# A change to a kernel

A Trainium2 kernel in raw Bass for eight cores. Each change is traced through the code before it is run; then its result is given, and at the end why.

## The inputs

From the reference program:

~~~python
kernel_name = 'mk_vit_tower_d1_tok_img768_r4_8f8e4e'
~~~

The reference program's inputs, by name, type and shape, before any split over the cores:

~~~text
x: float32 [64, 3, 224, 224]
L0_tok_W: float32 [192, 768]
L0_tok_b: float32 [192]
L0_attn_qkv_w: float32 [576, 192]
L0_attn_proj_w: float32 [192, 192]
L0_attn_proj_b: float32 [192]
L0_attn_rpe_w: float32 [16, 8]
L0_ffn_w_fc_sh: float32 [192, 192]
L0_ffn_w_proj_sh: float32 [192, 192]
L0_ffn_w1: float32 [8, 192, 192]
L0_ffn_w2: float32 [8, 192, 192]
L0_ffn_router_w: float32 [8, 192]
L0_ffn_balance_bias: float32 [8]
~~~

## The kernel

This version passes the check below. Parts that the changes do not touch are left out, as marked.

~~~python
import numpy as np
import concourse.bass as bass
from concourse import mybir
from concourse.alu_op_type import AluOpType as ALU
from contextlib import ExitStack
CORES = 8
IMAGES, CHANNELS, SIDE = 64, 3, 224
GRID = 14
PATCH = SIDE // GRID
TOKENS = GRID * GRID
C = 192
HEADS = 12
HD = C // HEADS
EXPERTS = 8
EPS = 1e-5
PAIRS = IMAGES // 2 // CORES
HALF = TOKENS // 2
TILES = 4
PT = 2 * TOKENS
KX = CHANNELS * PATCH * PATCH // 128
CLO = 128
CHI = C - CLO
CD = C + CHI
SLOT = 32
GROUPS = HEADS // 4
NEAR = 3
VD = C + HEADS * NEAR
HID = (EXPERTS + 1) * C
HT = (HID + 127) // 128
RT = EXPERTS * C // 128
SHARED = HT - RT
SHARED_ORDER = [*reversed(range(RT, HT))]
LAST_ROWS = HID - 128 * (HT - 1)
UNITS = 2 * HEADS // 2
OGROUPS = 2 * GROUPS
PROB_BUFS = 2
# ... lines 37 to 39 left out
ALL_UNITS = PAIRS * UNITS
HEADS_IN_ALL = 2 * ALL_UNITS
SCORES, PROBT, OUT = 3, 3, 4
# ... lines 43 to 66 stand in the diff
    at = np.stack(np.meshgrid(np.arange(GRID), np.arange(GRID), indexing="ij"), -1).reshape(-1, 2).astype(np.float64)
    far = np.round(np.sqrt(((at[:, None] - at[None]) ** 2).sum(-1)))
# ... lines 69 to 77 left out
def planned(table, S):
    return [(f, n) for f in reversed(range(PAIRS)) for n in table.get(S - UNITS * (f + 1), ())]
def qk_due(S):
    if S == 0:
        return [(0, GROUPS - 1)]
    return [((S - at) // UNITS + 1, g) for g, at in enumerate(QK_AT)
            if (S - at) % UNITS == 0 and 1 <= (S - at) // UNITS + 1 < PAIRS]
def tiles_due(S, part):
# ... lines 86 to 97 stand in the diff
def shared_by_parts(S, part):
    uses = [(("fc", f, i), True, True) for f, i in tiles_due(S, part)]
    uses += [(("y", f, group, b), not second, second) for f, group, b, second in chunks_due(S, part)]
    if (S, part) in PATCHES_AT:
# ... lines 102 to 104 left out
def ring_uses(S, part):
    p, s = divmod(S, UNITS)
    f, q = p - 1, p + 1
    keys = []
    if 0 <= f < PAIRS:
# ... lines 110 to 116 stand in the diff
            keys.append(("v", p, 1))
        if q < PAIRS and s == XT_AT:
# ... lines 119 to 123 left out
def bank_plan():
    bank_of, before, last = {}, {}, {}
# ... lines 126 to 141 left out
    for S in range(SLOTS):
# ... lines 143 to 149 left out
                if closes:
                    closed[bank_of[key]] = count
# ... lines 152 to 158 stand in the diff
    return next(group for group, tiles in enumerate(PASS_TILES) if SHARED + i in tiles)
def vit_kernel(nc, a, out):
# ... lines 161 to 166 left out
    with ctx:
        def sb(name, shape, dt=f32):
            return ctx.enter_context(nc.sbuf_tensor(name, shape, dt))
# ... lines 170 to 178 left out
        w_fc = sb("w_fc", [128, 2, 2, HT * 128], f32r)
        w_out = sb("w_out", [128, HT, C])
        b_rt = sb("b_rt", [HALF, TILES, EXPERTS])
        masks = sb("masks", [HALF, 2, NEAR, TOKENS], mybir.dt.uint8)
# ... lines 183 to 195 stand in the diff
        xt = sb("xt", [128, 3, PT], f32r)
        x2t = sb("x2t", [128, 3, PT], f32r)
# ... lines 198 to 204 left out
        inv_sum = sb("inv_sum", [HALF, TILES, HEADS])
# ... lines 206 to 216 left out
        late_gates = sb("late_gates", [128, RT - EARLY_GATES, PT])
        hid = sb("hid", [128, RT + SHARED, PT])
        high = sb("high", [128, PT], f32r)
# ... lines 220 to 233 stand in the diff
        q_high = k[:, 1]
        bank = [ctx.enter_context(nc.psum_tensor(f"bank{i}", [128, 512], f32)) for i in range(8)]
        def at(*use):
            return bank[BANK_OF[use]]
# ... lines 238 to 240 left out
        masks_ready, fc_high_ready, fc_low_ready = sem("masks_ready"), sem("fc_high_ready"), sem("fc_low_ready")
        warm_in, constants_set = sem("warm_in"), sem("constants_set")
        weights_split, qk_w_split, qk_w_ready, bias_w_ready, bias_w_in = (
# ... lines 244 to 252 stand in the diff
        scores_ready, biased, max_ready, probs_ready = (
            sem("scores_ready"), sem("biased"), sem("max_ready"), sem("probs_ready"))
# ... lines 255 to 257 left out
        inv_ready, inv_wide_in, inv_spread, o_normed = sem("inv_ready"), sem("inv_wide_in"), sem("inv_spread"), sem("o_normed")
        proj_ready, h2_ready = sem("proj_ready"), sem("h2_ready")
        x2t_ready, x2t_high_in, x2t_in, logits_in, logits_ready, exp_ready = (
            sem("x2t_ready"), sem("x2t_high_in"), sem("x2t_in"), sem("logits_in"), sem("logits_ready"), sem("exp_ready"))
        routing = sem("routing")
        comb_ready, combt_ready, combt_in = sem("comb_ready"), sem("combt_ready"), sem("combt_in")
# ... lines 264 to 266 left out
        fc_ready, r_ready, squared, hid_by_pool, hid_by_vector = (
# ... lines 268 to 287 left out
        def emptied(engine, use):
# ... lines 289 to 319 left out
            elif by_vector(*n):
                engine.wait_ge(hid_by_vector, RT * n[0] + n[1] + 1 - relus(n[0], n[1] + 1))
            else:
                engine.wait_ge(r_ready, relus(n[0], n[1] + 1))
        def hidden_done(engine, n):
            f, i = divmod(n, RT)
            if by_vector(f, i):
                engine.wait_ge(hid_by_vector, n + 1 - relus(f, i + 1))
            else:
                engine.wait_ge(hid_by_pool, relus(f, i + 1))
        def hid_free(engine, f, group):
            if f:
                engine.wait_ge(y_ready, PASSES * (f - 1) + 2 * group + 2)
        def rows_of(j):
            return 128 if j < HT - 1 else LAST_ROWS
        block = ctx.enter_context(nc.Block())
        @block.sync
        def _(sp):
# ... lines 338 to 353 left out
            sp.wait_ge(bias_w_ready, 2)
            load(late_loads, late_w_in)
            for q in range(2, PAIRS):
                load_x(q)
            def load_gates(f):
                sp.wait_ge(combt_in, f + 1)
                if f:
                    sp.wait_ge(hid_by_pool, RT * f)
                def rows_from(e, rows):
                    return comb_t[e:128:EXPERTS, :].unsqueeze(1).to_broadcast([COPIES, rows // COPIES, PT])
                for n in range(EXPERTS // 2):
                    e, i = 2 * n, 3 * n
                    sp.dma_start(gates(i), rows_from(e, 128)).then_inc(gates_in[n], 16)
                    sp.dma_start(gates(i + 1)[0:64], rows_from(e, 64)).then_inc(gates_in[n], 16)
                    sp.dma_start(gates(i + 1)[64:128], rows_from(e + 1, 64)).then_inc(gates_in[n], 16)
                    sp.dma_start(gates(i + 2), rows_from(e + 1, 128)).then_inc(gates_in[n], 16)
# ... lines 370 to 378 left out
            sp.wait_ge(y_stored, 2 * 16 * PAIRS)
        @block.gpsimd
        def _(pool):
            pool.memset(minus_half[:], -0.5).then_inc(constants_set, 1)
# ... lines 383 to 391 stand in the diff
                tiles = h[:, q, 2 * b:2 * b + 2, :]
                pool.tensor_tensor(tiles, tiles, b_tok[:].to_broadcast([HALF, 2, C]), ALU.add).then_inc(h_ready, 1)
            def proj_bias(q):
                pool.wait_ge(xn_ready[0], q + 1)
                pool.wait_ge(late_w_in, 16 * len(late_loads))
                pool.tensor_tensor(h[:, q], h[:, q], b_proj[:].to_broadcast([HALF, TILES, C]), ALU.add).then_inc(h_pb_ready, 1)
            def v_low(q, b):
                pool.wait_ge(v_high_in, 2 * q + b + 1)
                for e in range(4):
                    at = v[:, 2 * b:2 * b + 2, e::4, :]
# ... lines 402 to 406 left out
            def fc_low(j):
                cols = slice(j * 128, (j + 1) * 128)
                pool.wait_ge(fc_high_ready, j + 1)
                pool.tensor_tensor(w_fc[:, 1, :, cols], fc_raw[:, :, cols], plain(w_fc[:, 0, :, cols]),
                                   ALU.subtract).then_inc(fc_low_ready, 1)
            def shared_square(f, n):
# ... lines 413 to 424 stand in the diff
            def low_probs(U, jt):
# ... lines 426 to 428 left out
                if jt == 1:
                    pool.tensor_tensor(probs_th[:, U % 2, jt, :], probs_t[:, jt, :],
                                       one[:].to_broadcast([HALF, PT]), ALU.mult).then_inc(probs_high_ready, 1)
# ... lines 432 to 438 stand in the diff
            v_low(0, 0)
# ... lines 440 to 458 stand in the diff
                    token_bias(*H_RAW_AT[S])
                if p < PAIRS and s == V_AT[1]:
                    v_low(p, 1)
                if p < PAIRS and s == PROJ_BIAS_AT:
# ... lines 463 to 469 left out
        def _(act):
            def fc_high(j):
                cols = slice(j * 128, (j + 1) * 128)
                act.wait_ge(fc_w_in, 16)
                nc.scalar.copy(w_fc[:, 0, :, cols], fc_raw[:, :, cols]).then_inc(fc_high_ready, 1)
            def h_raw(q, b):
# ... lines 476 to 481 stand in the diff
                for c in range(2):
                    act.wait_ge(xt_ready, 2 * q + c + 1)
                    nc.scalar.copy(xt[:, 0, :] if c == 0 else high[:], at("xt", q, c)[:, 0:PT]).then_inc(xt_high_in, 1)
            def x2t_out(f):
                act.wait_ge(xt_in, 2 * min(f + 2, PAIRS))
                for c in range(2):
                    act.wait_ge(x2t_ready, 2 * f + c + 1)
                    nc.scalar.copy(x2t[:, 0, :] if c == 0 else high[:], at("x2t", f, c)[:, 0:PT]).then_inc(x2t_high_in, 1)
            def qk_high(q, g):
# ... lines 491 to 493 left out
                nc.scalar.activation(k[:, 0, g, :], at("qk", q, g, 1)[:, 0:PT], ACT.Identity,
                                     bias=k_far[:, 0:1]).then_inc(qk_high_in, 1)
# ... lines 496 to 507 left out
            def exponentials(U, e):
# ... lines 509 to 513 left out
                for half in range(2):
                    last = nc.scalar.activation(
                        probs[:, U % PROB_BUFS, e, half, :], scores[0:HALF, half * TOKENS:(half + 1) * TOKENS], ACT.Exp,
                        bias=neg_max[:, U % PROB_BUFS, e, half:half + 1],
                        accum_out=prob_sum[:, pair % 2, 2 * img + half, 2 * hp + e:2 * hp + e + 1])
                last.then_inc(probs_ready, 1)
            def inv_widened(f):
# ... lines 521 to 527 stand in the diff
                    if U >= 2:
                        act.wait_ge(pv_done, U - 1)
                    nc.scalar.copy(probs_th[:, U % 2, jt, :], bank[PROBT][0:HALF, 0:PT])
                if U >= 1:
                    act.wait_ge(probs_low_ready, 2 * (U - 1) + jt + 1)
                nc.scalar.copy(probs_t[:, jt, :], bank[PROBT][0:HALF, 0:PT]).then_inc(probst_in, 1)
            def o_out(U):
                pair, img, hp = unit(U)
                act.wait_ge(pv_done, U + 1)
                if pair:
                    act.wait_ge(proj_ready, 2 * pair)
                nc.scalar.copy(o[:, hp // 2, img * TOKENS:(img + 1) * TOKENS], bank[OUT][:, 0:TOKENS]).then_inc(o_in, 1)
            def shared_out(f):
                hid_free(act, f, 0)
                for n in range(SHARED):
                    rows = rows_of(SHARED_ORDER[n])
                    act.wait_ge(shared_ready, SHARED * f + n + 1)
                    if n == 0:
                        if f:
                            act.wait_ge(hid_by_pool, RT * f)
                        nc.scalar.copy(logits_t, at("shared", f, n)[LAST_ROWS:LAST_ROWS + EXPERTS, 0:PT]).then_inc(logits_in, 1)
                    nc.scalar.activation(hid[0:rows, RT + n, :], at("shared", f, n)[0:rows, 0:PT],
                                         ACT.Relu).then_inc(shared_relu, 1)
            def tile_out(f, i):
                if by_vector(f, i):
                    return
# ... lines 554 to 561 stand in the diff
            v_out(0, 0)
            for S in range(SLOTS):
                p, s = divmod(S, UNITS)
                f, q = p - 1, p + 1
# ... lines 566 to 581 stand in the diff
                    probst_out(S - 1, 1)
                if S in H_RAW_AT:
                    h_raw(*H_RAW_AT[S])
                if chain and s == X2T_AT:
# ... lines 586 to 595 stand in the diff
                        for gates_sem in gates_in:
                            act.wait_ge(gates_sem, 4 * 16 * f)
                    nc.scalar.copy(comb_t[:], at("combt", f)[:, 0:PT]).then_inc(combt_in, 1)
# ... lines 599 to 611 left out
        def _(dve):
# ... lines 613 to 627 left out
            def value_weights():
                for c in range(2):
                    dve.wait_ge(bias_w_ready, c + 1)
                    nc.vector.tensor_copy(w_vd_in[:, c, C:VD], at("bw", c)[:, 0:HEADS * NEAR]).then_inc(bias_w_in, 1)
# ... lines 632 to 634 left out
                nc.vector.tensor_tensor(w_vd[:, 1], w_vd_in, plain(w_vd[:, 0]), ALU.subtract).then_inc(bias_w_in, 1)
            def statistics(which, src, b):
# ... lines 637 to 666 stand in the diff
                return nc.vector.scalar_tensor_tensor(out=out_ap, in0=plain(high), scalar=low_rows[0:rows, which:which + 1],
                                                      in1=value, op0=ALU.mult, op1=ALU.add)
            def h_from(b):
                dve.wait_ge(tok_ready, 2 * b + 2)
                nc.vector.tensor_tensor(
                    h[:, 0, 2 * b:2 * b + 2, :], at("tok", 0, b)[0:HALF, 0:2 * C].rearrange("q (t c) -> q t c", t=2),
                    b_tok[:].to_broadcast([HALF, 2, C]), ALU.add).then_inc(first_h_ready, 1)
# ... lines 674 to 704 left out
            def row_max(U, e):
# ... lines 706 to 708 left out
                nc.vector.tensor_reduce(neg_max[:, U % PROB_BUFS, e, :],
                                        at("scores", 2 * U + e)[0:HALF, 0:PT].rearrange("q (i t) -> q i t", i=2), AX.X, ALU.max,
                                        negate=True).then_inc(max_ready, 1)
            def o_norm(f, g):
# ... lines 713 to 725 stand in the diff
                dve.wait_ge(x2t_high_in, 2 * f + 2)
                stack(x2t[:, 2, :], high[:], at("x2t", f, 1)[:, 0:PT], LOW_CHI).then_inc(x2t_in, 1)
# ... lines 728 to 761 left out
            def gated_square(f, i):
                value, tile = at("fc", f, i)[:, 0:PT], hid[:, i, :]
                dve.wait_ge(fc_ready, RT * f + i + 1)
                dve.wait_ge(gates_in[i // 3], 4 * 16 * (f + 1))
                hid_free(dve, f, group_of(i))
                nc.vector.scalar_tensor_tensor(out=tile, in0=value, scalar=0.0, in1=gates(i),
                                               op0=ALU.max, op1=ALU.mult).then_inc(gated_ready, 1)
                dve.wait_ge(gated_ready, RT * f + i + 1 - relus(f, i + 1))
                nc.vector.tensor_tensor(tile, value, tile, ALU.mult).then_inc(hid_by_vector, 1)
            def pass_added(f, group, b):
                rows = h[:, f, 2 * b:2 * b + 2, :]
                dve.wait_ge(y_ready, PASSES * f + 2 * group + b + 1)
                if group:
                    dve.wait_ge(y_in, PASSES * f + 2 * group + b - 1)
                last = group == len(PASS_TILES) - 1
                if last and f:
                    dve.wait_ge(y_stored, 2 * 16 * f)
                nc.vector.tensor_tensor(y[:, 2 * b:2 * b + 2, :] if last else rows,
                                        at("y", f, group, b)[0:HALF, 0:2 * C].rearrange("q (t c) -> q t c", t=2),
                                        rows, ALU.add).then_inc(y_in, 1)
            def last_y_out():
                f = PAIRS - 1
                dve.wait_ge(y_stored, 2 * 16 * f)
                for b in range(2):
                    dve.wait_ge(y_ready, PASSES * f + b + 1)
                    nc.vector.tensor_tensor(y[:, 2 * b:2 * b + 2, :],
                                            at("last y", b)[0:HALF, 0:2 * C].rearrange("q (t c) -> q t c", t=2),
                                            h[:, f, 2 * b:2 * b + 2, :], ALU.add).then_inc(y_in, 1)
# ... lines 790 to 793 left out
            statistics(0, h[:, 0], 0)
# ... lines 795 to 804 stand in the diff
            qk_low(0, 0)
            qk_weights(2)
            dve.wait_ge(masks_ready, 2)
            for S in range(SLOTS):
                p, s = divmod(S, UNITS)
                f, q = p - 1, p + 1
                chain = 0 <= f < PAIRS
# ... lines 812 to 814 left out
                if chain and s == INV_AT:
                    dve.wait_ge(probs_ready, 2 * UNITS * (f + 1))
                    nc.vector.reciprocal(inv_sum[:], prob_sum[:, f % 2]).then_inc(inv_ready, 1)
# ... lines 818 to 821 left out
                if chain and s == INV_AT + 1:
# ... lines 823 to 843 stand in the diff
                if chain and s == INV_LAST_AT + 1:
                    o_norm(f, 2)
                if q < PAIRS and s == LN1_AT:
# ... lines 847 to 855 stand in the diff
            last_y_out()
        @block.tensor
        def _(pe):
            def taken(*use):
                if BEFORE[use]:
                    emptied(pe, BEFORE[use])
                return at(*use)
            def bias_weights():
                pe.wait_ge(weights_split, 2)
                for c in range(2):
                    to = taken("bw", c)
# ... lines 867 to 884 left out
            def patch_products(q, t):
                pe.wait_ge(x_in[t], 16 * q + 16)
                to = taken("tok", q, t // 2) if t % 2 == 0 else at("tok", q, t // 2)
# ... lines 888 to 894 left out
            def qk_products(q, g):
                if g == 0:
                    pe.wait_ge(xt_in, 2 * q + 2)
                if q == 0:
                    pe.wait_ge(qk_w_ready, g + 1)
                for i in range(2):
                    cols = slice((i * GROUPS + g) * 128, (i * GROUPS + g + 1) * 128)
# ... lines 902 to 907 stand in the diff
                                    lambda n: xt[:, n, t * HALF:(t + 1) * HALF], True)
                last.then_inc(v_ready, 1)
            def scores(U, e):
                pair, img, hp = unit(U)
                to = taken("scores", 2 * U + e)
# ... lines 913 to 917 left out
                for half in range(2):
                    part = to[0:HALF, half * TOKENS:(half + 1) * TOKENS]
                    rows = slice(img * TOKENS + half * HALF, img * TOKENS + (half + 1) * HALF)
# ... lines 921 to 934 left out
            def values(U):
                pair, img, hp = unit(U)
                pe.wait_ge(probs_low_ready, 2 * U + 2)
                if hp == 0:
                    pe.wait_ge(v_in, 2 * pair + img + 1)
                to = taken("out", U // 2) if hp % 2 == 0 else at("out", U // 2)
                terms = [(e, jt, part) for e in range(2) for jt in range(2) for part in (probs_th, probs_tl)]
                for i, (e, jt, part) in enumerate(terms):
                    last = nc.tensor.matmul(to[:, 0:TOKENS], v[:, 2 * img + jt, 2 * hp + e, :],
                                            part[:, U % 2, jt, e * TOKENS:(e + 1) * TOKENS],
                                            start=hp % 2 == 0 and i == 0, stop=hp % 2 == 1 and i == len(terms) - 1)
                last.then_inc(pv_done, 1)
            def inverse_spread(f, g):
                pe.wait_ge(inv_wide_in, f + 1)
# ... lines 949 to 955 stand in the diff
                to = taken("proj", f, b)
# ... lines 957 to 971 left out
            def logits_transposed(f):
                pe.wait_ge(logits_in, f + 1)
                to = taken("logits", f)
                for t in range(TILES):
                    last = nc.tensor.matmul(to[0:HALF, t * EXPERTS:(t + 1) * EXPERTS],
                                            logits_t[:, t * HALF:(t + 1) * HALF],
                                            ident[LAST_ROWS:LAST_ROWS + EXPERTS, LAST_ROWS:LAST_ROWS + EXPERTS],
                                            start=True, stop=True)
                last.then_inc(logits_ready, 1)
# ... lines 981 to 989 left out
            def second_operands(f, n):
                shared = n < SHARED
                j = SHARED_ORDER[n] if shared else n - SHARED
                rows = rows_of(j)
                if shared:
                    pe.wait_ge(shared_hid, SHARED * f + n + 1)
                else:
                    hidden_done(pe, RT * f + j)
                return hid[0:rows, RT + n if shared else j, :], w_out[0:rows, j, :]
            def second_chunk(f, group, b, second):
                to = at("y", f, group, b) if second else taken("y", f, group, b)
                t = 2 * b + second
                for i, n in enumerate(PASS_TILES[group]):
                    tile, weights = second_operands(f, n)
                    last = nc.tensor.matmul(to[0:HALF, second * C:(second + 1) * C], tile[:, t * HALF:(t + 1) * HALF], weights,
# ... lines 1005 to 1023 stand in the diff
                f, q = p - 1, p + 1
                if 0 <= f < PAIRS:
                    if s == INV_AT:
# ... lines 1027 to 1032 left out
                    if s == X2T_AT:
                        pe.wait_ge(xn_ready[1], f + 1)
# ... lines 1035 to 1042 stand in the diff
                    v_products(p, 1)
                if q < PAIRS and s == XT_AT:
# ... lines 1045 to 1065 left out
            for S in range(SLOTS):
                if S + 1 < ALL_UNITS:
                    scores(S + 1, 0)
                if 0 <= S - 1 < ALL_UNITS:
# ... lines 1070 to 1075 stand in the diff
                    second_chunk(*chunk)
                if (S, 0) in PATCHES_AT:
                    patch_products(*PATCHES_AT[S, 0])
                if S + 1 < ALL_UNITS:
# ... lines 1080 to 1087 stand in the diff
                for chunk in chunks_due(S, 1):
# ... lines 1089 to 1096 stand in the diff
        return np.ascontiguousarray(np.stack([w[:CLO], np.concatenate([w[CLO:], w[CLO:]])], 1))
    r = {}
# ... lines 1099 to 1115 left out
    proj = np.zeros((GROUPS, 4, SLOT, C), f)
# ... lines 1117 to 1150 left out
~~~

## The check

Each version is built for the chip and then run in the instruction-level simulator with its race detector on. The run must end, and the outputs must be finite and agree with the reference within bounds. A version can fail by a data race, a semaphore race, a deadlock, NaN or inf, wrong values, a read of memory that it has not written, or a refusal by the build. The simulator fills memory that was never written with NaN and refuses most reads of bytes that still belong to an earlier tile.

## Change 1, to the kernel above

~~~diff
--- before.py
+++ after.py
@@ -43,24 +43,26 @@
 RING, WIDE_RING, WIDE_FROM = (5, 6, 7), (5, 6, 7, 2, 3, 4), ALL_UNITS + 3
 Y_LAST = (0, 1)
 VALUE_LAG = 2
-INV_AT, INV_LAST_AT, PROJ_AT, X2T_AT, HIDDEN_AT, LOGITS_AT, COMB_AT = 0, 1, 3, 5, 6, 7, 8
-TILES_AT = {(9, 0): (0,), (10, 0): (1, 2), (11, 0): (3, 4), (12, 0): (5,), (12, 1): (6,), (13, 0): (7,), (13, 1): (8,),
-            (14, 0): (9,), (15, 0): (10,), (16, 0): (11,)}
-GATING_LAG, SECOND_LAG = 2, 2
-VECTOR_TILES = (0, 2, 4, 6, 8, 9, 11)
+INV_AT, INV_LAST_AT, PROJ_AT, X2T_AT, HIDDEN_AT, LOGITS_AT, COMB_AT = 0, 1, 3, 4, 5, 6, 7
+TILES_AT = {(6, 0): (0,), (6, 1): (1,), (7, 0): (2, 3), (7, 1): (4,), (8, 0): (5,), (9, 0): (6, 7), (10, 0): (8,), (11, 0): (9,),
+            (12, 0): (10,), (12, 1): (11,)}
+SQUARED_AT = {7: (0, 1), 8: (2, 3, 4), 9: (5,), 10: (6, 7), 11: (8,), 12: (9,), 13: (10, 11)}
+GATED_AT = {9: (0, 1), 10: (2, 3), 11: (4, 5), 12: (6, 7), 13: (8,), 14: (9, 10), 15: (11,)}
+VECTOR_TILES = ((), (), (10, 11), (1, 3, 5, 7, 9, 10, 11))
 PASS_TILES = ((0, 1, 2, 3, 4), (5, 6, 7, 8), (9, 10, 11, 12, 13))
-CHUNKS_AT = {(14, 1): ((0, 0, 0),), (16, 0): ((0, 0, 1),), (16, 1): ((0, 1, 0),), (17, 0): ((0, 1, 1),),
-             (17, 1): ((1, 0, 0),), (18, 0): ((1, 0, 1),), (19, 0): ((1, 1, 0), (1, 1, 1)),
-             (19, 1): ((2, 0, 0),), (20, 0): ((2, 0, 1),), (20, 1): ((2, 1, 0),), (21, 0): ((2, 1, 1),)}
-ADDED_AT = {16: (0, 0), 17: (0, 1), 18: (1, 0), 19: (1, 1), 20: (2, 0), 21: (2, 1)}
+CHUNKS_AT = {(11, 0): ((0, 0, 0),), (12, 0): ((0, 0, 1),), (13, 0): ((0, 1, 0),), (13, 1): ((0, 1, 1),),
+             (14, 0): ((1, 0, 0), (1, 0, 1)), (14, 1): ((1, 1, 0),), (15, 0): ((1, 1, 1),),
+             (16, 0): ((2, 0, 0), (2, 0, 1)), (16, 1): ((2, 1, 0),), (17, 0): ((2, 1, 1),)}
+ADDED_FIRST_AT = {14: (0, 1)}
+ADDED_AT = {12: (0, 0), 14: (1, 0), 15: (1, 1), 16: (2, 0), 17: (2, 1)}
 PASSES = 2 * len(PASS_TILES)
-LAST_SECOND_AT = {11: (0, 1, 2), 12: (3, 4), 13: (5, 6), 14: (7, 8), 15: (9, 10), 16: (11, 12), 17: (13,)}
-SLOTS = PAIRS * UNITS + max(LAST_SECOND_AT) + 1
-LN1_AT, XN_AT, XT_AT, PROJ_BIAS_AT = 3, 6, 6, 5
+LAST_SECOND_AT = {8: (0, 1), 11: (2, 3), 12: (4, 5, 6), 13: (7, 8, 9), 14: (10, 11, 12, 13)}
+SLOTS = PAIRS * UNITS + 18
+LN1_AT, XN_AT, XT_AT, PROJ_BIAS_AT = 5, 6, 6, 6
 QK_AT, V_AT = (9, 10, 11), (8, 2)
-PATCHES_AT = {(0, 0): (1, 0), (1, 0): (1, 1), (1, 1): (1, 2), (2, 0): (1, 3), (3, 0): (2, 0), (3, 1): (2, 1), (4, 0): (2, 2),
-              (4, 1): (2, 3), (5, 1): (3, 0), (6, 0): (3, 1), (7, 0): (3, 2), (7, 1): (3, 3)}
-H_RAW_AT = {1: (1, 0), 2: (1, 1), 3: (2, 0), 4: (2, 1), 6: (3, 0), 7: (3, 1)}
+PATCHES_AT = {(0, 0): (1, 0), (1, 0): (1, 1), (2, 0): (1, 2), (3, 0): (1, 3), (4, 0): (2, 0), (5, 0): (2, 1), (6, 0): (2, 2),
+              (7, 0): (2, 3), (12, 0): (3, 0), (13, 0): (3, 1), (14, 0): (3, 2), (16, 0): (3, 3)}
+H_RAW_AT = {1: (1, 0), 3: (1, 1), 5: (2, 0), 7: (2, 1), 13: (3, 0), 16: (3, 1)}
 LOW_CHI, LOW_HD = range(2)
 def buckets():
     alpha, beta, gamma = 1.9, 3.8, 15.2
@@ -86,12 +88,14 @@
     return [(f, i) for f in reversed(range(PAIRS)) for i in TILES_AT.get((S - UNITS * (f + 1), part), ())]
 def all_tiles_due(S):
     return tiles_due(S, 0) + tiles_due(S, 1)
-def gating_due(S):
-    return [(f, i) for f, i in all_tiles_due(S - GATING_LAG) if f < PAIRS - 1] + [(f, i) for f, i in all_tiles_due(S) if f == PAIRS - 1]
+def squared_due(S):
+    return planned(SQUARED_AT, S)
+def gated_due(S):
+    return planned(GATED_AT, S)
 def chunks_due(S, part):
     return [(f, *chunk) for f in range(PAIRS - 1) for chunk in CHUNKS_AT.get((S - UNITS * (f + 1), part), ())]
-def added_due(S):
-    due = [(f, *ADDED_AT[S - UNITS * (f + 1)]) for f in range(PAIRS - 1) if S - UNITS * (f + 1) in ADDED_AT]
+def added_due(table, S):
+    due = [(f, *table[S - UNITS * (f + 1)]) for f in range(PAIRS - 1) if S - UNITS * (f + 1) in table]
     return due[0] if due else None
 def last_seconds_due(S):
     return [n for f, n in planned(LAST_SECOND_AT, S) if f == PAIRS - 1]
@@ -110,7 +114,7 @@
         chain = {(INV_AT, 1): [("inv", f, 0), ("inv", f, 1)], (INV_LAST_AT, 1): [("inv", f, 2)],
                  (PROJ_AT, 0): [("proj", f, 0)], (PROJ_AT, 1): [("proj", f, 1)],
                  (X2T_AT, 1): [("x2t", f, 0), ("x2t", f, 1)], (HIDDEN_AT, 1): [("shared", f, n) for n in range(SHARED)],
-                 (LOGITS_AT, 1): [("logits", f)], (COMB_AT, 1): [("combt", f)]}
+                 (LOGITS_AT, 0): [("logits", f)], (COMB_AT, 1): [("combt", f)]}
         keys += chain.get((s, part), [])
     if part:
         if p < PAIRS and s == V_AT[1]:
@@ -152,7 +156,7 @@
     return bank_of, before
 BANK_OF, BEFORE = bank_plan()
 def by_vector(f, i):
-    return f == PAIRS - 1 and i in VECTOR_TILES
+    return i in VECTOR_TILES[f]
 def relus(f, i):
     return sum(not by_vector(g, n) for g in range(f + 1) for n in range(i if g == f else RT))
 def group_of(i):
@@ -183,13 +187,15 @@
         ident = sb("ident", [128, 128])
         low_rows = sb("low_rows", [128, 2])
         expert_no = sb("expert_no", [HALF, TILES, EXPERTS])
-        minus_half = sb("minus_half", [HALF, TILES])
         one = sb("one", [HALF, 1])
         x = sb("x", [128, TILES, KX, HALF])
         h = sb("h", [HALF, PAIRS, TILES, C])
         stats = sb("stats", [HALF, 2, TILES, 6])
         moments = sb("moments", [HALF, 2, TILES, 2])
         var_eps = sb("var_eps", [HALF, 2, TILES])
+        minus_mean = sb("minus_mean", [HALF, 2, TILES])
+        neg_mean = sb("neg_mean", [HALF, 2, TILES])
+        minus_half = sb("minus_half", [HALF, TILES])
         rstd = sb("rstd", [HALF, 2, TILES])
         act_warm = sb("act_warm", [HALF, 1])
         xn = sb("xn", [HALF, TILES, CD])
@@ -220,14 +226,17 @@
         spacer = sb("spacer", [HALF, 1])
         probs = probs_rows[0:HALF]
         y = x[:].rearrange("q t k c -> q (t k c)")[0:HALF, 0:TILES * C].rearrange("q (t c) -> q t c", t=TILES)
-        inv_wide = x[:].rearrange("q t k c -> q (t k c)")[0:HALF, TILES * C:TILES * C + TILES * HEADS * SLOT].rearrange(
-            "q (t n d) -> q t n d", t=TILES, n=HEADS)
+        early_inv, late_inv = [ap.rearrange("q (t n d) -> q t n d", t=TILES, n=HEADS) for ap in (
+            hid[0:HALF].rearrange("q j t -> q (j t)")[:, 0:TILES * HEADS * SLOT],
+            x[:].rearrange("q t k c -> q (t k c)")[0:HALF, TILES * C:TILES * C + TILES * HEADS * SLOT])]
         early_gates = w_tok[:].rearrange("q k c -> q (k c)")[:, 0:EARLY_GATES * PT].rearrange("q (j t) -> q j t", j=EARLY_GATES)
         comb = xn[:].rearrange("q t c -> q (t c)")[:, 0:TILES * 128].rearrange("q (t a e) -> q t a e", t=TILES, e=EXPERTS)
         routes = b_tok[:].rearrange("q a c -> q (a c)")[:, 0:5 * TILES * EXPERTS].rearrange("q (a t e) -> q a t e", a=5, t=TILES)
         sig, hot = routes[:, 0:3], routes[:, 3:5]
         no_rows = v[0:1, 0].rearrange("q n c -> q (n c)")[:, SLOT:SLOT + 128]
         diff = v_raw[:, :, C:VD]
+        def inv_wide(f):
+            return late_inv if f else early_inv
         def gates(i):
             return early_gates[:, i] if i < EARLY_GATES else late_gates[:, i - EARLY_GATES]
         logits_t = late_gates[LAST_ROWS:LAST_ROWS + EXPERTS, 0, :]
@@ -244,9 +253,9 @@
             sem("weights_split"), sem("qk_w_split"), sem("qk_w_ready"), sem("bias_w_ready"), sem("bias_w_in"))
         tok_ready, first_h_ready, h_raw_in, h_ready, h_pb_ready = (
             sem("tok_ready"), sem("first_h_ready"), sem("h_raw_in"), sem("h_ready"), sem("h_pb_ready"))
-        stats_ready, moments_ready, var_ready, rstd_ready, xn_written, xn_ready = (
+        stats_ready, moments_ready, factors_in, rstd_ready, norm_ready, xn_written, xn_ready = (
             [sem(name + which) for which in ("_1", "_2")]
-            for name in ("stats_ready", "moments_ready", "var_ready", "rstd_ready", "xn_written", "xn_ready"))
+            for name in ("stats_ready", "moments_ready", "factors_in", "rstd_ready", "norm_ready", "xn_written", "xn_ready"))
         xt_ready, xt_high_in, xt_in = sem("xt_ready"), sem("xt_high_in"), sem("xt_in")
         qk_ready, qk_high_in, qk_in = sem("qk_ready"), sem("qk_high_in"), sem("qk_in")
         v_ready, v_raw_in, v_high_in, v_in = sem("v_ready"), sem("v_raw_in"), sem("v_high_in"), sem("v_in")
@@ -383,9 +392,11 @@
             pool.memset(one[:], 1.0).then_inc(constants_set, 1)
             pool.memset(v[:].bitcast(f32), 0.0).then_inc(constants_set, 1)
             pool.wait_ge(constants_set, 3)
-            def inverse_std(which, n):
-                pool.wait_ge(var_ready[which], n + 1)
+            def norm_factors(which, n):
+                pool.wait_ge(factors_in[which], 2 * n + 2)
                 pool.tensor_tensor(rstd[:, which], var_eps[:, which], minus_half[:], ALU.pow).then_inc(rstd_ready[which], 1)
+                pool.wait_ge(rstd_ready[which], n + 1)
+                pool.tensor_tensor(neg_mean[:, which], minus_mean[:, which], rstd[:, which], ALU.mult).then_inc(norm_ready[which], 1)
             def token_bias(q, b):
                 pool.wait_ge(h_raw_in, 2 * (q - 1) + b + 1)
                 pool.wait_ge(norm_w_in, 16 * len(norm_loads))
@@ -413,12 +424,16 @@
                 tile = hid[0:rows_of(SHARED_ORDER[n]), RT + n, :]
                 pool.wait_ge(shared_relu, SHARED * f + n + 1)
                 pool.tensor_tensor(tile, tile, tile, ALU.mult).then_inc(shared_hid, 1)
-            def gated_square(f, i):
+            def tile_squared(f, i):
                 if by_vector(f, i):
                     return
                 tile = hid[:, i, :]
                 pool.wait_ge(r_ready, relus(f, i + 1))
                 pool.tensor_tensor(tile, tile, tile, ALU.mult).then_inc(squared, 1)
+            def tile_gated(f, i):
+                if by_vector(f, i):
+                    return
+                tile = hid[:, i, :]
                 pool.wait_ge(gates_in[i // 3], 4 * 16 * (f + 1))
                 pool.wait_ge(squared, relus(f, i + 1))
                 pool.tensor_tensor(tile, tile, gates(i), ALU.mult).then_inc(hid_by_pool, 1)
@@ -432,7 +447,7 @@
                     pool.wait_ge(probs_high_ready, U + 1)
                 pool.tensor_tensor(probs_tl[:, U % 2, jt, :], probs_t[:, jt, :],
                                    plain(probs_th[:, U % 2, jt, :]), ALU.subtract).then_inc(probs_low_ready, 1)
-            inverse_std(0, 0)
+            norm_factors(0, 0)
             pool.wait_ge(masks_raw_in, 16 * len(mask_loads))
             for half in range(2):
                 pool.tensor_copy(masks[:, half].rearrange("q m t -> q (m t)"), masks_raw[half]).then_inc(masks_ready, 1)
@@ -440,19 +455,18 @@
             for S in range(SLOTS):
                 p, s = divmod(S, UNITS)
                 f, q = p - 1, p + 1
-                now = gating_due(S)
                 if 0 <= S - 1 < ALL_UNITS:
                     low_probs(S - 1, 0)
-                if q < PAIRS and s == LN1_AT + 1:
-                    inverse_std(0, q)
-                if 0 <= f < PAIRS and s == PROJ_AT + 1:
-                    inverse_std(1, f)
-                for tile in now[:1]:
-                    gated_square(*tile)
+                if 0 <= f < PAIRS and s == X2T_AT:
+                    norm_factors(1, f)
+                for tile in gated_due(S):
+                    tile_gated(*tile)
                 if 0 <= S - 1 < ALL_UNITS:
                     low_probs(S - 1, 1)
-                for tile in now[1:]:
-                    gated_square(*tile)
+                if q < PAIRS and s == LN1_AT:
+                    norm_factors(0, q)
+                for tile in squared_due(S):
+                    tile_squared(*tile)
                 if S < HT:
                     fc_low(S)
                 if S in H_RAW_AT:
@@ -476,6 +490,22 @@
                 act.wait_ge(tok_ready, TILES * q + 2 * b + 2)
                 nc.scalar.copy(h[:, q, 2 * b:2 * b + 2, :],
                                at("tok", q, b)[0:HALF, 0:2 * C].rearrange("q (t c) -> q t c", t=2)).then_inc(h_raw_in, 1)
+            def normalised(which, n, src):
+                act.wait_ge(norm_ready[which], n + 1)
+                if which:
+                    act.wait_ge(xt_ready, 2 * min(n + 2, PAIRS))
+                    if n:
+                        act.wait_ge(combt_ready, n)
+                elif n:
+                    act.wait_ge(xt_ready, 2 * n)
+                    if n > 1:
+                        act.wait_ge(x2t_ready, 2 * (n - 1))
+                for t in range(TILES):
+                    last = nc.scalar.activation(xn[:, t, 0:C], src[:, t, :], ACT.Identity, bias=neg_mean[:, which, t:t + 1],
+                                                scale=rstd[:, which, t:t + 1])
+                last.then_inc(xn_written[which], 1)
+                act.wait_ge(xn_written[which], n + 1)
+                nc.scalar.copy(xn[:, :, C:CD], xn[:, :, CLO:C]).then_inc(xn_ready[which], 1)
             def xt_out(q):
                 if q > 1:
                     act.wait_ge(x2t_in, 2 * (q - 1))
@@ -521,7 +551,10 @@
                 act.wait_ge(inv_ready, f + 1)
                 if f:
                     act.wait_ge(inv_spread, GROUPS * f)
-                nc.scalar.copy(inv_wide[:], inv_sum[:].unsqueeze(3).to_broadcast([HALF, TILES, HEADS, SLOT])).then_inc(inv_wide_in, 1)
+                else:
+                    act.wait_ge(fc_high_ready, HT)
+                    act.wait_ge(fc_low_ready, HT)
+                nc.scalar.copy(inv_wide(f), inv_sum[:].unsqueeze(3).to_broadcast([HALF, TILES, HEADS, SLOT])).then_inc(inv_wide_in, 1)
             def probst_out(U, jt):
                 act.wait_ge(probst_ready, 2 * U + jt + 1)
                 if jt == 0:
@@ -554,8 +587,9 @@
                 act.wait_ge(fc_ready, RT * f + i + 1)
                 hid_free(act, f, group_of(i))
                 nc.scalar.activation(hid[:, i, :], at("fc", f, i)[:, 0:PT], ACT.Relu).then_inc(r_ready, 1)
-            act.wait_ge(constants_set, 1)
-            nc.scalar.activation(act_warm[:], minus_half[:, 0:1], ACT.Exp)
+            act.wait_ge(constants_set, 2)
+            nc.scalar.activation(act_warm[:], one[:], ACT.Exp)
+            normalised(0, 0, h[:, 0])
             xt_out(0)
             act.wait_ge(attn_w_in, 16 * len(attn_loads))
             qk_high(0, 0)
@@ -566,16 +600,24 @@
                 chain = 0 <= f < PAIRS
                 if S < ALL_UNITS:
                     exponentials(S, 0)
+                if 0 <= S - 1 < ALL_UNITS:
+                    probst_out(S - 1, 0)
                 if chain and s == INV_AT:
                     inv_widened(f)
-                if 0 <= S - 1 < ALL_UNITS:
-                    probst_out(S - 1, 0)
                 if S == 0:
                     qk_high(0, 1)
                 if 0 <= S - VALUE_LAG - 1 < ALL_UNITS and (S - VALUE_LAG - 1) % 2 == 1:
                     o_out(S - VALUE_LAG - 1)
+                if chain and s == LOGITS_AT:
+                    act.wait_ge(logits_ready, f + 1)
+                    nc.scalar.activation(sig[:, 0].rearrange("q t e -> q (t e)"),
+                                         at("logits", f)[0:HALF, 0:TILES * EXPERTS], ACT.Exp, scale=-1.0).then_inc(exp_ready, 1)
                 for tile in tiles_due(S, 0):
                     tile_out(*tile)
+                if chain and s == X2T_AT:
+                    normalised(1, f, h[:, f])
+                if q < PAIRS and s == XN_AT:
+                    normalised(0, q, h[:, q])
                 if S < ALL_UNITS:
                     exponentials(S, 1)
                 if 0 <= S - 1 < ALL_UNITS:
@@ -586,10 +628,6 @@
                     x2t_out(f)
                 if chain and s == HIDDEN_AT:
                     shared_out(f)
-                if chain and s == LOGITS_AT:
-                    act.wait_ge(logits_ready, f + 1)
-                    nc.scalar.activation(sig[:, 0].rearrange("q t e -> q (t e)"),
-                                         at("logits", f)[0:HALF, 0:TILES * EXPERTS], ACT.Exp, scale=-1.0).then_inc(exp_ready, 1)
                 if chain and s == COMB_AT:
                     act.wait_ge(combt_ready, f + 1)
                     if f:
@@ -637,30 +675,16 @@
                 for t in (2 * b, 2 * b + 1):
                     last = nc.vector.bn_stats(stats[:, which, t, :], src[:, t, :])
                 last.then_inc(stats_ready[which], 1)
-            def normalise_begin(which, n):
+            def moments_of(which, n):
                 dve.wait_ge(stats_ready[which], 2 * n + 2)
                 nc.vector.memset(spacer[:], 0.0)
                 for t in range(TILES):
                     last = nc.vector.bn_aggr(moments[:, which, t, :], stats[:, which, t, :])
                 last.then_inc(moments_ready[which], 1)
                 dve.wait_ge(moments_ready[which], n + 1)
-                nc.vector.tensor_scalar(var_eps[:, which], moments[:, which, :, 1], EPS, None, ALU.add).then_inc(var_ready[which], 1)
-            def normalise_end(which, n, src):
-                dve.wait_ge(rstd_ready[which], n + 1)
-                if which:
-                    dve.wait_ge(xt_ready, 2 * min(n + 2, PAIRS))
-                    if n:
-                        dve.wait_ge(combt_ready, n)
-                elif n:
-                    dve.wait_ge(xt_ready, 2 * n)
-                    if n > 1:
-                        dve.wait_ge(x2t_ready, 2 * (n - 1))
-                for t in range(TILES):
-                    last = nc.vector.tensor_scalar(xn[:, t, 0:C], src[:, t, :], moments[:, which, t, 0:1], rstd[:, which, t:t + 1],
-                                                   ALU.subtract, ALU.mult)
-                last.then_inc(xn_written[which], 1)
-                dve.wait_ge(xn_written[which], n + 1)
-                nc.vector.tensor_copy(xn[:, :, C:CD], xn[:, :, CLO:C]).then_inc(xn_ready[which], 1)
+                nc.vector.tensor_scalar(var_eps[:, which], moments[:, which, :, 1], EPS, None, ALU.add).then_inc(factors_in[which], 1)
+                nc.vector.tensor_scalar(minus_mean[:, which], moments[:, which, :, 0], -1.0, None,
+                                        ALU.mult).then_inc(factors_in[which], 1)
             def low_part(out_ap, value, high):
                 return nc.vector.tensor_tensor(out_ap, value, plain(high), ALU.subtract)
             def stack(out_ap, high, value, which, rows=128):
@@ -713,13 +737,14 @@
                 dve.wait_ge(inv_spread, GROUPS * f + g + 1)
                 dve.wait_ge(o_in, OGROUPS * f + GROUPS + g + 1)
                 nc.vector.tensor_tensor(o[:, g, :], at("inv", f, g)[:, 0:PT], o[:, g, :], ALU.mult).then_inc(o_normed, 1)
-            def h2_from(f):
-                for b in range(2):
-                    dve.wait_ge(proj_ready, 2 * f + b + 1)
-                    dve.wait_ge(h_pb_ready, f + 1)
-                    rows = h[:, f, 2 * b:2 * b + 2, :]
-                    nc.vector.tensor_tensor(rows, at("proj", f, b)[0:HALF, 0:2 * C].rearrange("q (t c) -> q t c", t=2),
-                                            rows, ALU.add).then_inc(h2_ready, 1)
+            def h2_from(f, b):
+                dve.wait_ge(proj_ready, 2 * f + b + 1)
+                dve.wait_ge(h_pb_ready, f + 1)
+                rows = h[:, f, 2 * b:2 * b + 2, :]
+                nc.vector.tensor_tensor(rows, at("proj", f, b)[0:HALF, 0:2 * C].rearrange("q (t c) -> q t c", t=2),
+                                        rows, ALU.add).then_inc(h2_ready, 1)
+                dve.wait_ge(h2_ready, 2 * f + b + 1)
+                statistics(1, h[:, f], b)
             def x2t_stacks(f):
                 dve.wait_ge(x2t_high_in, 2 * f + 1)
                 low_part(x2t[:, 1, :], at("x2t", f, 0)[:, 0:PT], x2t[:, 0, :]).then_inc(x2t_in, 1)
@@ -795,10 +820,9 @@
             h_from(1)
             dve.wait_ge(first_h_ready, 2)
             statistics(0, h[:, 0], 1)
-            normalise_begin(0, 0)
+            moments_of(0, 0)
             qk_weights(0)
             bias_weights()
-            normalise_end(0, 0, h[:, 0])
             value_weights()
             xt_stacks(0)
             qk_weights(1)
@@ -823,21 +847,16 @@
                     o_norm(f, 0)
                     o_norm(f, 1)
                 if chain and s == PROJ_AT + 1:
-                    h2_from(f)
-                    dve.wait_ge(h2_ready, 2 * f + 2)
-                    statistics(1, h[:, f], 0)
-                    statistics(1, h[:, f], 1)
-                    normalise_begin(1, f)
-                if chain and s == X2T_AT:
-                    normalise_end(1, f, h[:, f])
+                    h2_from(f, 1)
+                    moments_of(1, f)
                 if chain and s == X2T_AT + 1:
                     x2t_stacks(f)
-                if q < PAIRS and s == XN_AT:
-                    normalise_end(0, q, h[:, q])
-                if q < PAIRS and s == XT_AT + 1:
+                if q < PAIRS and s == XT_AT + 2:
                     xt_stacks(q)
                 if chain and s == LOGITS_AT + 1:
                     route(f)
+                if added_due(ADDED_FIRST_AT, S):
+                    pass_added(*added_due(ADDED_FIRST_AT, S))
                 if S < ALL_UNITS:
                     bias(S, 1)
                     row_max(S, 1)
@@ -847,9 +866,11 @@
                     dve.wait_ge(h_ready, 2 * q)
                     statistics(0, h[:, q], 0)
                     statistics(0, h[:, q], 1)
-                    normalise_begin(0, q)
-                if added_due(S):
-                    pass_added(*added_due(S))
+                    moments_of(0, q)
+                if chain and s == PROJ_AT:
+                    h2_from(f, 0)
+                if added_due(ADDED_AT, S):
+                    pass_added(*added_due(ADDED_AT, S))
                 for tile in all_tiles_due(S):
                     if by_vector(*tile):
                         gated_square(*tile)
@@ -902,6 +923,7 @@
                     channels(taken("qk", q, g, i)[:, 0:PT], lambda part, c: w_qk[:, part, c, cols],
                              lambda n: xt[:, n, :], False).then_inc(qk_ready, 1)
             def v_products(q, b):
+                pe.wait_ge(xt_in, 2 * q + 2)
                 to = taken("v", q, b)
                 for t in (2 * b, 2 * b + 1):
                     last = channels(to[0:HALF, (t % 2) * VD:(t % 2 + 1) * VD], lambda part, c: w_vd[:, part, c],
@@ -949,7 +971,7 @@
                 to = taken("inv", f, g)
                 for t in range(TILES):
                     last = nc.tensor.transpose(to[:, t * HALF:(t + 1) * HALF],
-                                               inv_wide[:, t, 4 * g:4 * g + 4, :].rearrange("q e d -> q (e d)"), ident[0:HALF, 0:HALF])
+                                               inv_wide(f)[:, t, 4 * g:4 * g + 4, :].rearrange("q e d -> q (e d)"), ident[0:HALF, 0:HALF])
                 last.then_inc(inv_spread, 1)
             def projection(f, b):
                 pe.wait_ge(o_normed, GROUPS * (f + 1))
@@ -1005,19 +1027,19 @@
                                             start=i == 0, stop=i == len(PASS_TILES[group]) - 1)
                 if second:
                     last.then_inc(y_ready, 1)
-            def last_second_product(n):
-                tile, weights = second_operands(PAIRS - 1, n)
+            def last_second_products(tiles):
+                operands = [(n, *second_operands(PAIRS - 1, n)) for n in tiles]
                 for b in range(2):
-                    if n == 0:
-                        to = taken("last y", b)
+                    to = taken("last y", b) if 0 in tiles else at("last y", b)
+                    if 0 in tiles:
                         for part in range(4):
                             nc.tensor.matmul(to[0:HALF, part * C // 2:(part + 1) * C // 2], no_rows[:, 0:HALF], no_rows[:, 0:C // 2],
                                              start=part == 0, stop=False)
-                    for t in (2 * b, 2 * b + 1):
-                        last = nc.tensor.matmul(at("last y", b)[0:HALF, (t % 2) * C:(t % 2 + 1) * C],
-                                                tile[:, t * HALF:(t + 1) * HALF], weights,
-                                                start=False, stop=n == HT - 1 and t % 2 == 1)
-                    if n == HT - 1:
+                    for n, tile, weights in operands:
+                        for t in (2 * b, 2 * b + 1):
+                            last = nc.tensor.matmul(to[0:HALF, (t % 2) * C:(t % 2 + 1) * C], tile[:, t * HALF:(t + 1) * HALF],
+                                                    weights, start=False, stop=n == HT - 1 and t % 2 == 1)
+                    if HT - 1 in tiles:
                         last.then_inc(y_ready, 1)
             def short_products(S):
                 p, s = divmod(S, UNITS)
@@ -1035,8 +1057,6 @@
                         transposes("x2t", f, x2t_ready)
                     if s == HIDDEN_AT:
                         shared_products(f)
-                    if s == LOGITS_AT:
-                        logits_transposed(f)
                     if s == COMB_AT:
                         gates_transposed(f)
                 if p < PAIRS and s == V_AT[1]:
@@ -1070,6 +1090,8 @@
                     probs_transposed(S - 1, 0)
                 if 0 <= S // UNITS - 1 < PAIRS and S % UNITS == PROJ_AT:
                     projection(S // UNITS - 1, 0)
+                if 0 <= S // UNITS - 1 < PAIRS and S % UNITS == LOGITS_AT:
+                    logits_transposed(S // UNITS - 1)
                 for tile in tiles_due(S, 0):
                     tile_products(*tile)
                 for chunk in chunks_due(S, 0):
@@ -1080,8 +1102,6 @@
                     scores(S + 1, 1)
                 if 0 <= S - 1 < ALL_UNITS:
                     probs_transposed(S - 1, 1)
-                if 0 <= S - VALUE_LAG < ALL_UNITS:
-                    values(S - VALUE_LAG)
                 short_products(S)
                 for tile in tiles_due(S, 1):
                     tile_products(*tile)
@@ -1089,8 +1109,10 @@
                     second_chunk(*chunk)
                 if (S, 1) in PATCHES_AT:
                     patch_products(*PATCHES_AT[S, 1])
-                for n in last_seconds_due(S):
-                    last_second_product(n)
+                if 0 <= S - VALUE_LAG < ALL_UNITS:
+                    values(S - VALUE_LAG)
+                if last_seconds_due(S):
+                    last_second_products(last_seconds_due(S))
 def lay_out(i):
     f = np.float32
     def two(w):
~~~

### Trace

1. The hunks, in order.
- Schedule tables: `INV_AT` stays 0. X2T, HIDDEN, LOGITS and COMB move one slot earlier. Tiles, chunks, adds, patches and `H_RAW_AT` move, and `SQUARED_AT` and `GATED_AT` are new.
- `ring_uses`: logits go to part 0. This feeds `bank_plan`.
- `by_vector`: now per pair.
- Buffers: `minus_mean` and `neg_mean` are added. `inv_wide` is split into `early_inv` (over `hid`) and `late_inv` (over `x`).
- Semaphores: `factors_in` and `norm_ready` replace `var_ready`.
- Pool: `norm_factors`, and the gated square is split in two. The slot loop is reordered.
- Act: `normalised` moves here, `inv_widened` gains waits, the warm-up reads `one`, and `probst_out(S - 1, 0)` now stands before `inv_widened`.
- Vector: `moments_of`, `h2_from(f, b)`, and adds in two tables.
- PE: a wait in `v_products`, `logits_transposed` moved, `values` later, and the last products batched.

2. Constants. `PAIRS = 64 // 2 // 8 = 4`, `UNITS = 12`, `ALL_UNITS = 48`, `HALF = 98`, `PT = 392`. `HID = 9 * 192 = 1728`, so `HT = (1728 + 127) // 128 = 14`, `RT = 12`, `SHARED = 2`. `SLOTS = 48 + 18 = 66`. The old value was 48 + 17 + 1 = 66, the same.

3. Start of normalisation. Vector's `moments_of(0, 0)` increments `factors_in[0]` twice. Pool waits for `2 * n + 2 = 2`, computes `rstd`, waits for `rstd_ready` 1, writes `neg_mean` and increments `norm_ready`. Act waits for `norm_ready` 1, then reads both as bias and scale. The result is x*rstd - mean*rstd, which is the same value as before. All operands are [98, 1] columns in SBUF, which an ACTIVATE may take as pointers. Each element is written before it is read. This closes on `act.wait_ge(norm_ready[which], n + 1)`.

4. Warm-up. Act reads `one` after `constants_set` 2. The increments in Pool's order are `minus_half`, `one`, `v`. The Trainium skill (PSUM page) states that the GpSimd queue is strict FIFO, while the GPSIMD page warns that cores may run ahead. An instruction completes only when all eight cores have finished, and each core serves the instructions in order, so the second increment means that `one` is written. This closes.

5. Pair 1's first norm. Patches (1,0) to (1,3) are issued on PE at S = 0, 1, 2 and 3. `h_raw(1,0)` is at S = 1 and needs `tok_ready` 4 + 2 = 6, given at PE's S = 1. `h_raw(1,1)` is at S = 3 and needs 8, given at S = 3. Vector's statistics are at S = 5 and wait for `h_ready` 2. Pool's `norm_factors(0, 1)` is at S = 5 after `low_probs(4, 1)`. Act's `normalised(0, 1)` is at S = 6 and waits for `norm_ready` 2. The chain runs forward, so no cycle arises here.

6. `early_inv` covers `4 * 12 * 32 = 1536` floats, that is, hid tiles 0 to 3 (1536 / 392 = 3.9). The reads of `fc_raw` are guarded by the new waits:
`act.wait_ge(fc_high_ready, HT)` and `act.wait_ge(fc_low_ready, HT)`, both for 14. They stand in `inv_widened(0)`. Can 14 be reached at that point?

7. Act calls `inv_widened(f)` under `chain and s == INV_AT`. For f = 0, p = 1 and s = 0, so S = 12. Act's order in that slot is now `exponentials(12, 0)`, `probst_out(11, 0)`, `inv_widened(0)`, and later `exponentials(12, 1)` and `probst_out(11, 1)`.

8. The increments of `fc_low_ready` come from Pool's `fc_low(j)`, one each: `ALU.subtract).then_inc(fc_low_ready, 1)`. The call is `if S < HT: fc_low(S)`, late in each Pool slot. S = 0 gives 1, S = 5 gives 6, S = 11 gives 12, S = 12 gives 13 and S = 13 gives 14. So the value 14 needs Pool to finish most of slot 13, while Act asks for it in slot 12. Could Pool run ahead of Act by that much?

9. Pool at S = 12: `low_probs(11, 0)` consumes the `probs_t[:, 0]` that Act wrote in `probst_out(11, 0)`, which was moved ahead of `inv_widened`, so it passes. `norm_factors(1, f)` is not due (s = 0, `X2T_AT` is 4). `gated_due(12)` holds nothing, because the first key is 9 relative to S = 12. Then comes `low_probs(11, 1)`, which reads `probs_t[:, 1, :]`. For U = 11 that half is written only by Act's `nc.scalar.copy(probs_t[:, jt, :], ...).then_inc(probst_in, 1)` with jt = 1, issued after `inv_widened(0)` in the same slot. The wait line of `low_probs` is left out. It must cover the Act write, by the increment on `probst_in` or a later one of Act, and all of these stand behind `inv_widened(0)`. Pool therefore stops here with `fc_low_ready` at 12.

10. Does the deadlock hang on the unseen wait? If Pool did not wait there, it would read stale or racing `probs_t`, a fault in the baseline, which passes. Moreover, the printed Act line `act.wait_ge(probs_low_ready, 2 * (U - 1) + jt + 1)` shows the strict alternation the pair keeps. At S = 13 Pool would again need `probst_out(12, 0)`, which lies behind the block too. So 14 is out of reach on either count.

11. Could another place supply the missing increments? Pool's code from `norm_factors(0, 0)` through `v_low(0, 0)` to the slot loop is printed and has no `fc_low` call. A second source outside the loop would also make the subtraction run twice on a tile. The calls of `fc_high` are in lines left out; Act's printed prologue has none, so whether `fc_high_ready` is 14 by then cannot be settled. The finding does not need it.

12. Rest of the cycle: Act is in-order, so it cannot issue `probst_out(11, 1)` past its own wait. Pool cannot issue `fc_low(12)` or `fc_low(13)` past `low_probs(11, 1)`. PE soon stops in `values(11)`, which waits for `probs_low_ready` 24, with 23 reached. Vector stops when scores stop. Nothing releases Act.

13. Other places, briefly. `v_products` waits for `xt_in` `2 * q + 2`. At slot 8 of pair 0 it asks for stacks that Vector issues in the same slot (Vector's `xt_stacks(q)` is at slot 8 of the previous pair), and at V_AT[1] = 2 for stacks already issued. `last_seconds_due` covers 0 to 13 exactly once, and `0 in tiles` holds only in the first batch. `SQUARED_AT` and `GATED_AT` each cover 0 to 11 once, with gating at or after squaring: tile 0 at 7 then 9, tile 11 at 13 then 15. `CHUNKS_AT` holds all twelve chunks, and the two add tables together hold the six adds in order. All of these lie after S = 12 for pair 0 or touch nothing that could free Act.

14. Weighing. Before S = 12 the changed normalisation chain closes. At S = 12 Act waits for a count that only Pool's slot 13 can give, while Pool waits for Act's second `probst_out` of slot 12. The cycle is in program order on both queues, so it holds on every schedule. The forecast is a deadlock, with Act held at `act.wait_ge(fc_low_ready, HT)`, or at the `fc_high_ready` wait in front of it.

Verdict before the run: it deadlocks (chance of passing: 4 in 100).

### Result

The version deadlocked.

~~~text
DeadlockException: Deadlock detected!
simulate(): machine quiescent with 8 timeline(s) still parked — deadlock:
  Core 0: ACT waits for an instruction of its own.
  Core 0: ACT is stuck at I-1160 (EventSemaphore, just before kernel.py:557): fc_high_ready (Sem112) is 12 and must be >= 14. ACT I-1171 (TensorCopy, kernel.py:488) would add 1, but comes 7 instructions after this wait, on the same engine; 1 more instruction would add to it.
  Core 0: SP is stuck at I-100 (DMACopy, kernel.py:375): combt_in (Sem175) is 0 and must be >= 1. ACT I-1342 (TensorCopy, kernel.py:636) would add 1, but comes 118 instructions after I-1160, where ACT is stuck; 3 more instructions would add to it.
  Core 0: PL is stuck at I-337 (TensorTensor, kernel.py:445): probst_in (Sem155) is 23 and must be >= 24. ACT I-1169 (TensorCopy, kernel.py:566) would add 1, but comes 6 instructions after I-1160, where ACT is stuck; 72 more instructions would add to it.
  Core 0: PE is stuck at I-4629 (EventSemaphore, just before kernel.py:973): inv_wide_in (Sem161) is 0 and must be >= 1. ACT I-1161 (TensorCopy, kernel.py:557) would add 1, but comes 1 instruction after I-1160, where ACT is stuck; 3 more instructions would add to it.
  Core 0: DVE is stuck at I-2568 (EventSemaphore, just before kernel.py:739): inv_spread (Sem162) is 0 and must be >= 1. PE I-4633 (Matmult, kernel.py:973) would add 1, but comes 4 instructions after I-4629, where PE is stuck; 11 more instructions would add to it.
~~~

## Trying a fix

Steps 6 to 12 found this deadlock. The message adds that ACT I-1160 waits on fc_high_ready, 12 of 14, for its own later I-1171; PL I-337 waits on probst_in, 23 of 24, as step 9 traced. Repair: count only the 1536 / 128 = 12 blocks that early_inv likely covers.

~~~diff
--- before.py
+++ after.py
@@ -553,6 +553,6 @@
                     act.wait_ge(inv_spread, GROUPS * f)
                 else:
-                    act.wait_ge(fc_high_ready, HT)
-                    act.wait_ge(fc_low_ready, HT)
+                    act.wait_ge(fc_high_ready, TILES * HEADS * SLOT // 128)
+                    act.wait_ge(fc_low_ready, TILES * HEADS * SLOT // 128)
                 nc.scalar.copy(inv_wide(f), inv_sum[:].unsqueeze(3).to_broadcast([HALF, TILES, HEADS, SLOT])).then_inc(inv_wide_in, 1)
             def probst_out(U, jt):
~~~

Both counts of 12 come from slots 0 to 11, before Act's wait in slot 12, so Act goes on to the second probst_out and the ring opens. The risk is the left-out layout of fc_raw: if it is a view of hid with the 2 outermost, blocks 12 and 13 begin at float 1536 or later and stay clear of early_inv. Another layout could race. The rescheduled chain after slot 12 has not run yet and could hide a second fault. Chance of passing: 72 in 100.

The patched version deadlocked.

~~~text
DeadlockException: Deadlock detected!
simulate(): machine quiescent with 14 timeline(s) still parked — deadlock:
  Core 0: ACT waits for PL, PL waits for ACT.
  Core 0: ACT is stuck at I-2055 (TensorCopy, kernel.py:581): hid_by_pool (Sem187) is 34 and must be >= 36. PL I-854 (TensorTensor, kernel.py:439) would add 1, but comes 6 instructions after I-843, where PL is stuck; 4 more instructions would add to it.
  Core 0: PL is stuck at I-843 (TensorTensor, kernel.py:426): shared_relu (Sem182) is 6 and must be >= 7. ACT I-2056 (Activation, kernel
~~~

### A second try, on top of the first

The first fault is gone: the run is past slot 12, and a second one shows. ACT I-2055, in shared_out, needs hid_by_pool 36 with 34 reached. That is RT * f for f = 3. The new VECTOR_TILES row for pair 2, (10, 11), leaves Pool 12 + 12 + 10 = 34. Pool's I-854 belongs to pair 3, behind I-843, which waits for Act's shared_relu 7. The message is cut there. load_gates has the same slip. Both can instead ask for relus(f - 1, RT) from Pool and Vector's 2 finished tiles, since both engines read the gates. The same table gives Vector tile 1 of pair 3 in slot 54, where gated_square waits for gates_in. Those gates need route(3), later on Vector in slot 55. So tile 1 goes to Act and Pool, whose tables already name it.

~~~diff
--- before.py
+++ after.py
@@ -49,5 +49,5 @@
 SQUARED_AT = {7: (0, 1), 8: (2, 3, 4), 9: (5,), 10: (6, 7), 11: (8,), 12: (9,), 13: (10, 11)}
 GATED_AT = {9: (0, 1), 10: (2, 3), 11: (4, 5), 12: (6, 7), 13: (8,), 14: (9, 10), 15: (11,)}
-VECTOR_TILES = ((), (), (10, 11), (1, 3, 5, 7, 9, 10, 11))
+VECTOR_TILES = ((), (), (10, 11), (3, 5, 7, 9, 10, 11))
 PASS_TILES = ((0, 1, 2, 3, 4), (5, 6, 7, 8), (9, 10, 11, 12, 13))
 CHUNKS_AT = {(11, 0): ((0, 0, 0),), (12, 0): ((0, 0, 1),), (13, 0): ((0, 1, 0),), (13, 1): ((0, 1, 1),),
@@ -340,4 +340,10 @@
             if f:
                 engine.wait_ge(y_ready, PASSES * (f - 1) + 2 * group + 2)
+        def gates_free(engine, f):
+            if f:
+                pooled = relus(f - 1, RT)
+                engine.wait_ge(hid_by_pool, pooled)
+                if pooled < RT * f:
+                    engine.wait_ge(hid_by_vector, RT * f - pooled)
         def rows_of(j):
             return 128 if j < HT - 1 else LAST_ROWS
@@ -367,6 +373,5 @@
             def load_gates(f):
                 sp.wait_ge(combt_in, f + 1)
-                if f:
-                    sp.wait_ge(hid_by_pool, RT * f)
+                gates_free(sp, f)
                 def rows_from(e, rows):
                     return comb_t[e:128:EXPERTS, :].unsqueeze(1).to_broadcast([COPIES, rows // COPIES, PT])
@@ -577,6 +582,5 @@
                     act.wait_ge(shared_ready, SHARED * f + n + 1)
                     if n == 0:
-                        if f:
-                            act.wait_ge(hid_by_pool, RT * f)
+                        gates_free(act, f)
                         nc.scalar.copy(logits_t, at("shared", f, n)[LAST_ROWS:LAST_ROWS + EXPERTS, 0:PT]).then_inc(logits_in, 1)
                     nc.scalar.activation(hid[0:rows, RT + n, :], at("shared", f, n)[0:rows, 0:PT],
~~~

For f = 3 both sites now ask for 34 from Pool and 2 from Vector, all due by slot 50, before Act's slot 53. Vector's first tile of pair 3 is now tile 3 in slot 55, behind route(3) in its own order, and PE, Act and SP can finish the gates meanwhile. The risks are the left-out bank plan, which could tie the gates to a bank that Vector still holds, and a race or count in left-out lines of the last pair. Chance of passing: 74 in 100.

The patched version passed the check.

The run confirms that both deadlocks are gone and, in the simulator only, not on a chip, that outputs agree. That cures the faults. `VECTOR_TILES` gives up Vector's tile 1 of pair 3, a small part of the change; no run tested that hunk, or the waits in `load_gates` and `shared_out`, alone. The first try guessed at the left-out layout of `fc_raw`: the pass shows that 12 blocks suffice, not that 12 are needed.

## Why change 1 failed

A wait never opens when it asks for more than the increments that can be given without passing it. Here all of `fc_high_ready` comes from Act's own queue: 12 increments stand ahead of the wait, and the other 2 stand behind it. Before the change `inv_wide` lay over `x` alone, so Act asked nothing of the weight split here.

The later faults have two rules. Only the first of these faults was reported by a run; the second was read from the printed order. A cumulative threshold must follow each engine's share of the tiles; `f == PAIRS - 1` had kept Pool's share whole for every earlier pair. And a product on Vector that reads the gates must stand behind their routing on that queue; the earliest tile key, (9, 0), had stood after `COMB_AT` 8.

A chip would hang too: the Trainium skill's page "PSUM — Partial Sum Buffer" calls ScalarE's queue strict FIFO, and "Debugging Trainium Hangs" lists unsatisfiable waits.

The trace in hindsight. The deadlock was reached through the two right lines, but the chain chosen was only the second one. Steps 7 to 9 decided it. Step 12 is false in "PE soon stops in `values(11)`": PE stops in slot 12 in the inverse spread, waiting for `inv_wide_in`, and `values(11)` belongs to slot 13. It is also false in "Vector stops when scores stop": it waits for `inv_spread`. Step 6 took the overlap of `fc_raw` with `hid` from unseen lines. Step 9 rested on an unseen wait, which the message's `probst_in` confirms. Step 11 left `fc_high_ready` open; the message shows it short and fed by Act itself. So step 14 is off where it has Act waiting for Pool's slot 13: Act never got as far as the `fc_low_ready` wait, and its own queue alone closes the cycle. Step 13 checked that the tables are complete, but missed the later shortage in `load_gates` and `shared_out`, and the tile of pair 3 that Vector would gate ahead of its routing.

To carry over. When a buffer is laid over one still being consumed and waits for its last reader are added, find the slot in which each increment is issued, including those on the waiting engine itself. When work moves between engines by pair, recount every cumulative wait on their semaphores, and check that each moved piece still stands behind its inputs on its new queue.
